# Pacing of the gathered node tiles in a GNN and FFN kernel: more tiles on the gather path, uneven chunk quotas, staged edge loads, and a later consistency check

A Trainium2 kernel in Tile, reviewed for correctness before it was run.

## The reference

~~~python
import numpy as np
import jax
import jax.numpy as jnp
def _softmax(x, axis=-1):
    return jax.nn.softmax(x, axis=axis)
def _gelu(x):
    return jax.nn.gelu(x, approximate=True)
def _silu(x):
    return jax.nn.silu(x)
def _sigmoid(x):
    return jax.nn.sigmoid(x)
def _layernorm(x, axis=-1, eps=1e-05):
    m = jnp.mean(x, axis=axis, keepdims=True)
    v = jnp.var(x, axis=axis, keepdims=True)
    return (x - m) / jnp.sqrt(v + eps)
def _scatter_add(tgt, idx, src, axis=0):
    return tgt.at[idx].add(src)
def _segment_sum(src, seg, n):
    return jax.ops.segment_sum(src, seg, n)
kernel_name = 'mk_gnn_ffn_d1_gnn_r8_8d9202'
def setup_inputs(seed: int=0):
    np.random.seed(seed)
    _w = jnp.asarray
    def _rec_inputs():
        import jax
        import jax.numpy as jnp
        _gk = jax.random.key(seed)
        x = -0.0002117 + 1 * jax.random.normal(jax.random.fold_in(_gk, 1), (6250, 256), jnp.float32)
        _s = jax.random.randint(jax.random.fold_in(_gk, 2), (100000,), 0, 6250, jnp.int32)
        _d = jax.random.randint(jax.random.fold_in(_gk, 3), (100000,), 0, 6250, jnp.int32)
        _loop = jnp.arange(6250, dtype=jnp.int32)
        src = jnp.concatenate([_s, _d, _loop])
        dst = jnp.concatenate([_d, _s, _loop])
        _o = jnp.argsort(dst, stable=True)
        src = src[_o]
        dst = dst[_o]
        return (x, src, dst)
    x, src, dst = _rec_inputs()
    def _L0_gnn_setup():
        import jax, jax.numpy as jnp
        import numpy as np
        key = jax.random.key(seed)
        k0, k1, k2 = jax.random.split(key, 3)
        N, E, C_IN, C_HID = (12500, 200000, 256, 256)
        x = jax.random.normal(k0, (N, C_IN), dtype=jnp.float32)
        edge_index = jax.random.randint(k1, (2, E), 0, N, dtype=jnp.int64)
        W = jax.random.normal(k2, (C_IN, C_HID), dtype=jnp.float32) / np.sqrt(C_IN).astype(np.float32)
        b = jnp.zeros((C_HID,), dtype=jnp.float32)
        prelu_a = jnp.full((C_HID,), 0.25, dtype=jnp.float32)
        return {'x': x, 'edge_index': edge_index, 'k_centers': 7, 'W': W, 'b': b, 'prelu_a': prelu_a}
    _L0_gnn_all = _L0_gnn_setup()
    _L0_gnn_in = {k: v for k, v in _L0_gnn_all.items() if k in ('W', 'b', 'prelu_a')}
    del _L0_gnn_all
    def _L0_ffn_setup():
        import math
        import jax, jax.numpy as jnp
        import numpy as np
        CAPACITY_FACTOR = 1.25
        TOP_K = 2
        LN_EPS = 1e-05
        def _layer_norm(x, gamma, beta):
            mu = jnp.mean(x, axis=-1, keepdims=True)
            var = jnp.var(x, axis=-1, keepdims=True)
            return (x - mu) * jax.lax.rsqrt(var + LN_EPS) * gamma + beta
        key = jax.random.key(seed)
        ks = jax.random.split(key, 4)
        B, S, D, F, E = (8, 512, 256, 512, 8)
        x = jax.random.normal(ks[0], (B, S, D), dtype=jnp.float32)
        Wr = jax.random.normal(ks[1], (D, E), dtype=jnp.float32) / np.sqrt(D)
        br = jnp.zeros((E,), jnp.float32)
        W1 = jax.random.normal(ks[2], (E, D, F), dtype=jnp.float32) / np.sqrt(D)
        b1 = jnp.zeros((E, F), jnp.float32)
        W2 = jax.random.normal(ks[3], (E, F, D), dtype=jnp.float32) / np.sqrt(F)
        b2 = jnp.zeros((E, D), jnp.float32)
        gamma = jnp.ones((D,), jnp.float32)
        beta = jnp.zeros((D,), jnp.float32)
        return {'x': x, 'Wr': Wr, 'br': br, 'W1': W1, 'b1': b1, 'W2': W2, 'b2': b2, 'gamma': gamma, 'beta': beta}
    _L0_ffn_all = _L0_ffn_setup()
    _L0_ffn_in = {k: v for k, v in _L0_ffn_all.items() if k in ('Wr', 'br', 'W1', 'b1', 'W2', 'b2', 'gamma', 'beta')}
    del _L0_ffn_all
    return {'x': x, 'src': src, 'dst': dst, 'L0_gnn_W': _L0_gnn_in['W'], 'L0_gnn_b': _L0_gnn_in['b'], 'L0_gnn_prelu_a': _L0_gnn_in['prelu_a'], 'L0_ffn_Wr': _L0_ffn_in['Wr'], 'L0_ffn_br': _L0_ffn_in['br'], 'L0_ffn_W1': _L0_ffn_in['W1'], 'L0_ffn_b1': _L0_ffn_in['b1'], 'L0_ffn_W2': _L0_ffn_in['W2'], 'L0_ffn_b2': _L0_ffn_in['b2'], 'L0_ffn_gamma': _L0_ffn_in['gamma'], 'L0_ffn_beta': _L0_ffn_in['beta']}
def reference(x, src, dst, L0_gnn_W, L0_gnn_b, L0_gnn_prelu_a, L0_ffn_Wr, L0_ffn_br, L0_ffn_W1, L0_ffn_b1, L0_ffn_W2, L0_ffn_b2, L0_ffn_gamma, L0_ffn_beta):
    import jax
    import jax.numpy as jnp
    def _L0_gnn_ref(x, edge_index, k_centers, W, b, prelu_a):
        import jax, jax.numpy as jnp
        import numpy as np
        N = x.shape[0]
        loop = jnp.arange(N, dtype=edge_index.dtype)
        src = jnp.concatenate([edge_index[0], loop])
        dst = jnp.concatenate([edge_index[1], loop])
        deg = jax.ops.segment_sum(jnp.ones_like(dst, dtype=x.dtype), dst, num_segments=N)
        dinv = jnp.where(deg > 0, jax.lax.rsqrt(deg), jnp.zeros_like(deg))
        norm = dinv[src] * dinv[dst]
        h = x @ W
        out = jax.ops.segment_sum(h[src] * norm[:, None], dst, num_segments=N) + b
        return jnp.where(out > 0, out, prelu_a * out)
    def _L0_ffn_ref(x, Wr, br, W1, b1, W2, b2, gamma, beta):
        import math
        import jax, jax.numpy as jnp
        import numpy as np
        CAPACITY_FACTOR = 1.25
        TOP_K = 2
        LN_EPS = 1e-05
        def _layer_norm(x, gamma, beta):
            mu = jnp.mean(x, axis=-1, keepdims=True)
            var = jnp.var(x, axis=-1, keepdims=True)
            return (x - mu) * jax.lax.rsqrt(var + LN_EPS) * gamma + beta
        B, S, D = x.shape
        E = Wr.shape[1]
        N = B * S
        K = TOP_K
        logits = jnp.mean(x, axis=1) @ Wr + br
        routing_weights = jax.nn.softmax(logits, axis=-1)
        capacity = float(math.ceil(N * CAPACITY_FACTOR / E))
        expected_loads = routing_weights.sum(axis=0) * (N / B)
        scale = jnp.where(expected_loads > capacity, capacity / expected_loads, 1.0)
        routing_weights = jax.nn.softmax(routing_weights * scale, axis=-1)
        rw_tok = jnp.broadcast_to(routing_weights[:, None, :], (B, S, E)).reshape(N, E)
        top_w, top_i = jax.lax.top_k(rw_tok, K)
        top_w = jax.nn.softmax(top_w, axis=-1)
        xf = x.reshape(N, D)
        h = jax.nn.gelu(jnp.einsum('nd,edf->enf', xf, W1) + b1[:, None, :], approximate=False)
        y = jnp.einsum('enf,efd->end', h, W2) + b2[:, None, :]
        w_dense = jnp.zeros((N, E), x.dtype).at[jnp.arange(N)[:, None], top_i].add(top_w)
        out = jnp.einsum('ne,end->nd', w_dense, y).reshape(B, S, D)
        out = _layer_norm(out + x, gamma, beta)
        return out
    edge_index = jnp.stack([src, dst])
    x = x + _L0_gnn_ref(_layernorm(x, axis=-1), edge_index, 7, L0_gnn_W, L0_gnn_b, L0_gnn_prelu_a)
    x = x + _L0_ffn_ref(_layernorm(x, axis=-1)[None], L0_ffn_Wr, L0_ffn_br, L0_ffn_W1, L0_ffn_b1, L0_ffn_W2, L0_ffn_b2, L0_ffn_gamma, L0_ffn_beta)[0]
    return x
_drawn_inputs = setup_inputs
def setup_inputs(seed=0):
    import zlib
    import numpy as np
    out = dict(_drawn_inputs(seed))
    spreads = {'L0_gnn_b': (0.0, 0.1),
     'L0_gnn_prelu_a': (0.25, 0.6),
     'L0_ffn_br': (0.0, 0.1),
     'L0_ffn_b1': (0.0, 0.373),
     'L0_ffn_b2': (0.0, 0.1),
     'L0_ffn_gamma': (1.0, 0.2),
     'L0_ffn_beta': (0.0, 0.1)}
    factors = {'L0_ffn_Wr': 8.0}
    for name, (base, spread) in spreads.items():
        noise = np.random.default_rng([zlib.crc32(name.encode()), seed]).standard_normal(out[name].shape)
        drawn = base * np.exp(spread * noise) if base else spread * noise
        out[name] = jnp.asarray(drawn.astype(out[name].dtype))
    for name, factor in factors.items():
        out[name] = (out[name] * factor).astype(out[name].dtype)
    return out
~~~

## The kernel before

This version passed the check below.

Parts that the change does not touch are left out, as marked.

~~~python
import itertools
import math
from contextlib import ExitStack
import concourse.bass as bass
import concourse.tile as tile
from concourse import mybir
from concourse.bass import ds
from concourse.masks import make_identity
from concourse._compat import with_exitstack
F32 = mybir.dt.float32
BF16 = mybir.dt.bfloat16
F32R = mybir.dt.float32r
F16 = mybir.dt.float16
I32 = mybir.dt.int32
I16 = mybir.dt.int16
AF = mybir.ActivationFunctionType
OP = mybir.AluOpType
AX = mybir.AxisListType
DVE = mybir.EngineType.DVE
SP = mybir.EngineType.SP
ACT = mybir.EngineType.Activation
P = 128
FAR = 16383
LN_EPS = 1e-5
TOP_K = 2
CAPACITY_FACTOR = 1.25
PE = mybir.EngineType.PE
POOL = mybir.EngineType.Pool
# ... lines 29 to 47 left out
):
    nc = tc.nc
    N, D = x.shape
    (E,) = src.shape
    NE, _, FF = w1.shape
    NT = -(-N // P)
    ND = D // P
    NF = FF // P
    NCH = -(-E // P)
    NSB = -(-NCH // P)
    NPAD = NT * P
    NC = -(-NPAD // (2 * P))
    NPR = NC * P
    PK = 2 * NT
    TB = 7
    WP = 5
    WE = 512
    mu = 2.0 * E / N
    spans = [
        (max(0, int(j * mu - 6 * math.sqrt(j * mu))),
         min(WE, P + int(j * mu + 6 * math.sqrt(j * mu)))) for j in range(WP)
    ]
    whole = [(0, WE)] * WP
    assert NT % TB == 0 and D == 2 * P and N % 2 == 0 and PK <= P and E >= WE and NC % WP == 0
    NB_T = NT // TB
    QT = 4
    GC = 36
    GE = GC * P
    GQ = 2
    NQ = GC // GQ
    NGT = (NT - 5) * QT // (NQ + QT)
    NDT = NT - NGT
    G0 = NDT - 1 - NGT * NQ // QT
    assert E >= GE and GC % GQ == 0 and NQ % 2 == 0 and NQ > QT and G0 >= 4
    const = ctx.enter_context(tc.tile_pool(name="const", bufs=1))
    big = ctx.enter_context(tc.tile_pool(name="big", bufs=1))
    main = ExitStack()
    wide = main.enter_context(tc.tile_pool(name="wide", bufs=1))
    ap = main.enter_context(tc.tile_pool(name="ap", bufs=1))
    slots = main.enter_context(tc.tile_pool(name="slots", bufs=1))
    op2 = main.enter_context(tc.tile_pool(name="oh", bufs=2))
    dram = ctx.enter_context(tc.tile_pool(name="dram", bufs=1, space=bass.MemoryType.DRAM))
    def rows_of(i):
        return min(P, N - i * P)
    def node_rows(i):
        r = rows_of(i)
        return [(0, i * P, r)] + ([(r, 0, P - r)] if r < P else [])
    def bcast_row(pool, v, name, eng):
        t = pool.tile([P, v.shape[0]], F32, name=name)
        eng.dma_start(out=t, in_=v.partition_broadcast(P))
        return t
    NW = NC // WP
    WA = 3
    HG = 16
    def unit():
        return op2.tile([P, HG * (P + PK) // 2], F32, name="unit")
    assert HG * (P + PK) // 2 >= WP * P * 2
    HK = NT // 2
    assert NT == 2 * HK + 1
    dinv = big.tile([P, NT], F32, name="dinv")
    rs = big.tile([P, NT], F32, name="rs")
    sc = big.tile([P, NT], F32, name="sc")
    bad_i = big.tile([P, 1], I32, name="bad_i")
    mean2 = big.tile([P, NT], F32, name="mean2")
    rstd2 = big.tile([P, NT], F32, name="rstd2")
    hs_d = dram.tile([NPAD, D], F32, name="hs_d")
    hl_d = dram.tile([NPAD, 2 * D], F32, name="hl_d")
    tot = big.tile([P, 4], F32, name="tot")
    g_src = big.tile([P, NGT, GC], I32, name="g_src")
    g_dst = big.tile([P, NGT, GC], I32, name="g_dst")
    g_neg = g_dst.bitcast(F32)
    g_first = big.tile([P, NGT], F32, name="g_first")
    g_at = big.tile([P, NGT], I32, name="g_at")
    x1_d = dram.tile([NPAD, D], F32, name="x1_d")
    hp2 = [None] * NB_T
    pk_d = dram.tile([NSB * P * P, 2], F32, name="pk_d")
    ident_r = const.tile([P, P], F32R, name="ident_r")
    ident = ident_r.bitcast(F32)
    ident_b = const.tile([P, P], BF16, name="ident_b")
    iota_f = const.tile([P, P], F32, name="iota_f")
    ones = const.tile([P, P], F32, name="ones")
    acc = const.tile([P, D], F32, name="acc")
    back = const.tile([P, NE], F32, name="back")
    iota2 = wide.tile([P, P, 2], BF16, name="iota2")
    keyT = wide.tile([P, NPR], BF16, name="keyT")
    loT = wide.tile([P, NPR], BF16, name="loT")
    early = ap.tile([P, NT * P], F32, name="early", tag="a1")
    room = [0]
    def in_early(words, dtype):
        room[0] += words
        return early[:, room[0] - words : room[0]].bitcast(dtype)
    hk = []
    def h_room(i):
        t = ap.tile([P, NT * P], F32, name="hk", tag=f"a{i}")
        hk.append((i * HK, HK, t[:, : HK * D].rearrange("p (t d) -> p t d", d=D)))
    h_room(0)
    hk2 = wide.tile([P, 1, D], F32, name="hk2")
    def h_at(n, m=1):
        i = min(n // HK, 2)
        return hk[i][2][:, n - i * HK : n - i * HK + m, :]
    order = ExitStack()
    order.enter_context(tc.manual_schedule(engines={PE, DVE, ACT, SP, POOL}))
    with ExitStack() as ph:
        ep = ph.enter_context(tc.tile_pool(name="ep", bufs=1))
        wp = ph.enter_context(tc.tile_pool(name="wp", bufs=1))
        xt_ = ph.enter_context(tc.tile_pool(name="xt_", bufs=2))
        ps_t = ph.enter_context(tc.tile_pool(name="ps_t", bufs=2, space=bass.MemoryType.PSUM))
        ps_h = ph.enter_context(tc.tile_pool(name="ps_h", bufs=2, space=bass.MemoryType.PSUM))
        ps_k = ph.enter_context(tc.tile_pool(name="ps_k", bufs=1, space=bass.MemoryType.PSUM))
        ps_c = ph.enter_context(tc.tile_pool(name="ps_c", bufs=1, space=bass.MemoryType.PSUM))
# ... lines 158 to 160 left out
        edges = slots.tile([P, 2, NSB, P], I32, name="edges", tag="s1")
        def load_edges(t, v, pad, eng):
            if rest:
                nc.gpsimd.memset(t[:, fullb:, :], pad)
            eng.dma_start(
                out=t[:, :fullb, :],
# ... lines 167 to 174 left out
            if rcols:
# ... lines 176 to 178 left out
                )
            return t
        xbs, x_two = {}, [None]
        def x_load(i):
            if i % 2 == 0:
                x_two[0] = slots.tile([P, 2, TB, D], F32, name="xb", tag=f"s{2 + i // 2}")
# ... lines 185 to 195 left out
        w_sb = ep.tile([P, ND, D], F32, name="w_sb")
# ... lines 197 to 201 left out
        NG = NW * P
        g_i = in_early(NG, I32)
        nc.gpsimd.iota(g_i, pattern=[[1, NW], [NW, P]], base=0, channel_multiplier=0)
        g_h = in_early(NG // 2, F16)
        nc.vector.tensor_copy(g_h, g_i)
        mean_m = ep.tile([P, P], F32, name="mean_m")
        nc.vector.memset(mean_m, 1.0 / D)
        ones_b = ep.tile([P, 1], BF16, name="ones_b")
        nc.vector.memset(ones_b, 1.0)
        ident_0 = ep.tile([P, P], F32, name="ident_0")
        make_identity(nc, ident_0)
        q_i = ep.tile([P, NC], I32, name="q_i")
        nc.gpsimd.iota(q_i, pattern=[[2, NC]], base=0, channel_multiplier=2 * NC)
        iota_i = in_early(2 * P, I32).rearrange("p (i t) -> p i t", t=2)
        nc.gpsimd.iota(iota_i, pattern=[[1, P], [0, 2]], base=0, channel_multiplier=0)
        nc.gpsimd.memset(ones, 1.0)
        nc.gpsimd.memset(acc, 0.0)
        nc.gpsimd.memset(mean2[:, NT - 1 :], 0.0)
        nc.gpsimd.memset(rstd2[:, NT - 1 :], 0.0)
        gi = ep.tile([P, 2 * NGT + 1], I32, name="gi")
        nc.gpsimd.iota(gi[:, :NGT], pattern=[[P, NGT]], base=NDT * P, channel_multiplier=0)
        nc.gpsimd.iota(gi[:, NGT : 2 * NGT], pattern=[[-1, NGT]], base=0, channel_multiplier=1)
        nc.gpsimd.iota(gi[:, 2 * NGT :], pattern=[[0, 1]], base=0, channel_multiplier=GC)
        q_f = ep.tile([P, NC], F32, name="q_f")
        nc.vector.tensor_copy(q_f, q_i)
        q_a = ep.tile([P, NC], F32, name="q_a")
        nc.vector.tensor_scalar(q_a, q_f, -1.0, 0.5, op0=OP.mult, op1=OP.add)
        q_n = ep.tile([P, NC], F32, name="q_n")
        nc.vector.tensor_scalar(q_n, q_f, float(NT), None, op0=OP.mult)
        nc.vector.tensor_copy(ident_r, ident_0)
        nc.vector.tensor_copy(ident_b, ident_0)
        nc.vector.tensor_copy(g_first, gi[:, :NGT])
        g_before = ep.tile([P, NGT], F32, name="g_before")
        nc.vector.tensor_scalar(g_before, gi[:, NGT : 2 * NGT], float(NDT), None, op0=OP.is_lt)
        g_part = ep.tile([P, 1], F32, name="g_part")
        nc.vector.tensor_copy(g_part, gi[:, 2 * NGT :])
        nc.vector.tensor_copy(iota_f, iota_i[:, :, 0])
        nc.vector.tensor_copy(iota2, iota_i)
        nc.vector.tensor_scalar(back, iota_f[:, :NE], float(NE), None, op0=OP.subtract)
        base = ep.tile([P, NW, WP], F32, name="base")
        for j in range(WP):
            for wa, wz, (e0, e1) in ((0, NW - 1, spans[j]), (NW - 1, NW, whole[j])):
                nc.gpsimd.memset(
                    base[:, wa:wz, j], e0 + (e1 - e0) / 2.0 if j < WA else float(e0)
                )
        none = ep.tile([P, NC], F32, name="none")
# ... lines 248 to 251 left out
        pw = ps_h.tile([P, 2, D], F32, name="p")
# ... lines 253 to 257 left out
        pcnt = ps_c.tile([P, P], F32, name="pcnt")
        s_f = ep.tile([P, NSB], F32, name="s_f")
# ... lines 260 to 263 left out
        for b in range(NSB):
            cmp_ = cmps[b % 2]
            nc.vector.tensor_scalar(cmp_, g_h, s_f[:, b : b + 1], None, op0=OP.is_gt)
            for w in range(NW):
                nc.tensor.matmul(
                    pcnt[:, w : w + 1], cmp_[:, w * P : (w + 1) * P], ones_b,
                    start=(b == 0 and w == 0), stop=(b == NSB - 1), skip_group_check=True,
                )
        st_f = ep.tile([P, NW], F32, name="st_f")
        st_i = ep.tile([P, NW], I32, name="st_i")
        st_a = ep.tile([P, NW, WP], F32, name="st_a")
        nc.vector.tensor_scalar(st_f, pcnt[:, :NW], 1.0, 0.0, op0=OP.subtract, op1=OP.max)
        nc.vector.tensor_scalar(st_f, st_f, float(P), float(E - WE), op0=OP.mult, op1=OP.min)
        nc.vector.tensor_copy(st_i, st_f)
        pk = slots.tile([P, NSB, P, 2], F32, name="pk", tag="s0")
# ... lines 279 to 294 left out
        nc.vector.tensor_tensor(
            st_a, st_f.unsqueeze(2).to_broadcast([P, NW, WP]), base, OP.add
        )
        turned = {}
        NH = -(-NT // 2)
        def h_step(m, between):
            if m < NH:
                nt = min(2, NT - 2 * m)
                pt = ps_t.tile([P, 2, ND, P], F32, name="pt")
                for t in range(nt):
                    i, at = divmod(2 * m + t, TB)
                    for k in range(ND):
                        nc.tensor.transpose(
                            pt[:, t, k, :], xbs[i][:, at, k * P : (k + 1) * P], ident
                        )
                xT = xt_.tile([P, 2, ND, P], F32, name="xT")
                nc.scalar.copy(xT[:, :nt], pt[:, :nt])
                turned[m] = nt, xT
            between()
            if m > 0:
                nt, xT = turned.pop(m - 1)
                p = ps_h.tile([P, 2, D], F32, name="p")
                for t in range(nt):
# ... lines 318 to 324 left out
        def h_some(n, between=lambda: None):
            for m in itertools.islice(steps, n):
                h_step(m, between)
                n -= 1
            return n == 0
        st = ep.tile([P, NT, 6], F32, name="st")
        def x_stats(i):
            for t in range(TB):
                nc.vector.bn_stats(st[:, i * TB + t, :], xbs[i][:, t, :])
        r_f = ep.tile([P, NC], F32, name="r_f")
        r_i = ep.tile([P, NC], I32, name="r_i")
        junk = in_early(WE // 2, BF16)
        junk_a = in_early(WE // 2, BF16)
        wins, runs = {}, {}
        for w in range(NW):
            wins[w] = in_early(WE, I32)
            nc.gpsimd.indirect_dma_start(
                out=wins[w], out_offset=None, in_=dst.rearrange("(e o) -> e o", o=1),
                in_offset=bass.IndirectOffsetOnAxis(ap=st_i[:, w : w + 1], axis=0),
            )
        def search(w):
            c0 = w * WP
            for j, (e0, e1) in enumerate(spans if w < NW - 1 else whole):
                c = c0 + j
                if j < WA:
# ... lines 350 to 352 left out
                    )
                else:
                    nc.vector.tensor_scalar(
                        junk[:, e0:e1], wins[w][:, e0:e1], q_f[:, c : c + 1], 0.0,
                        op0=OP.is_lt, op1=OP.add, accum_out=r_f[:, c : c + 1],
                    )
            for j0, j1, by in ((WA, WP, 1.0), (0, WA, -0.5)):
                nc.vector.scalar_tensor_tensor(
                    r_i[:, c0 + j0 : c0 + j1], r_f[:, c0 + j0 : c0 + j1], by, st_a[:, w, j0:j1],
                    op0=OP.mult, op1=OP.add,
                )
            runs[w] = unit()[:, : WP * P * 2].rearrange("p (j e f) -> p j e f", j=WP, f=2)
            for j in itertools.chain(range(WA, WP), range(WA)):
                nc.gpsimd.indirect_dma_start(
                    out=runs[w][:, j].rearrange("p e f -> p (e f)"), out_offset=None, in_=pk_d,
                    in_offset=bass.IndirectOffsetOnAxis(ap=r_i[:, c0 + j : c0 + j + 1], axis=0),
                )
        ohs = {}
        def one_hots(u):
            if u * HG >= NDT * P // 2:
                return
            s = slice(u * HG, (u + 1) * HG)
            pair = []
            at, room_ = 0, unit().bitcast(BF16)
            for v, m in ((loT, P), (keyT, PK)):
                oh = room_[:, at : at + HG * m].rearrange("p (q m t) -> p q m t", m=m, t=2)
                at += HG * m
                nc.vector.tensor_tensor(
                    oh,
                    iota2[:, :m, :].unsqueeze(1).to_broadcast([P, HG // 2, m, 2]),
                    v[:, s].rearrange("p (q t) -> p q t", t=2).unsqueeze(2)
                    .to_broadcast([P, HG // 2, m, 2]),
                    OP.is_equal,
                )
                pair.append(oh)
            ohs[u] = pair
        ev = slots.tile([P, NPR, 2], BF16, name="ev", tag=f"s{NB_T - 1}")
        kts = {}
        def keys(w):
            key = kts[w] = wp.tile([P, WP, P], BF16, name="key")
            s = slice(w * WP, (w + 1) * WP)
            nc.vector.tensor_tensor(
                key, runs[w][:, :, :, 0], q_n[:, s].unsqueeze(2).to_broadcast([P, WP, P]),
                OP.subtract,
            )
        def turn_keys(w):
            key = kts.pop(w)
            s = slice(w * WP, (w + 1) * WP)
            lo = runs[w].rearrange("p j e f -> p j (e f)").bitcast(BF16)
            lo = lo.rearrange("p j (e f) -> p j e f", f=4)
            pks = [ps_k.tile([P, WP, P], BF16, name=f"pk{i}") for i in range(2)]
# ... lines 404 to 438 left out
        dm = ep.tile([P, NT], F32, name="dm")
        va = ep.tile([P, NT], F32, name="va")
        for w in range(NW):
# ... lines 442 to 445 left out
            if w + 4 == NB_T:
# ... lines 447 to 449 left out
                nc.vector.scalar_tensor_tensor(va, va, 1.0 / D, dm, op0=OP.mult, op1=OP.add)
                nc.vector.tensor_scalar(va, va, LN_EPS, None, op0=OP.add)
                nc.scalar.activation(rs, va, AF.Sqrt)
                nc.vector.reciprocal(rs, rs)
            h_some(2 if w + 1 < NW else 1)
            key_hots(w)
        pdeg = pcnt[:, NW : NW + NT]
        for n in range(NT):
            nc.tensor.matmul(
# ... lines 459 to 462 left out
        deg = ep.tile([P, NT], F32, name="deg")
# ... lines 464 to 467 left out
        def parts(n):
            i, t = divmod(n, TB)
            if t == 0:
                hp2[i] = slots.tile([P, TB, 2, D], F32R, name=f"hp{i}", tag=f"s{i}")
# ... lines 472 to 487 left out
        pto = ps_h.tile([P, 2, D], F32, name="p")
        nc.tensor.matmul(pto[:NT, 0, :P], deg, ones, start=True, stop=True)
        tto = ep.tile([P, P], F32, name="tto")
        nc.scalar.copy(tto[:NT], pto[:NT, 0, :P])
        nc.tensor.matmul(pto[:, 1, :NGT], tto[:NT], g_before[:NT], start=True, stop=True)
        g_s = ep.tile([P, NGT], F32, name="g_s")
        nc.vector.tensor_tensor(g_s, pto[:, 1, :NGT], g_first, OP.subtract)
        nc.vector.tensor_scalar(g_s, g_s, 0.0, float(E - GE), op0=OP.max, op1=OP.min)
        nc.vector.tensor_scalar(g_at, g_s, g_part, None, op0=OP.add)
        nc.vector.tensor_reduce(tot[:, 3:4], deg[:, NDT:], AX.X, OP.add)
        nc.vector.tensor_reduce(tot[:, 0:1], deg, AX.X, OP.add)
    with main:
# ... lines 500 to 502 left out
        wr_sb = const.tile([P, ND, NE], F32, name="wr_sb")
        nc.sync.dma_start(out=wr_sb, in_=wr.rearrange("(k p) e -> p k e", p=P))
        np_ = main.enter_context(tc.tile_pool(name="np", bufs=3))
        sp_ = main.enter_context(tc.tile_pool(name="sp", bufs=2))
        gp = main.enter_context(tc.tile_pool(name="gp", bufs=6))
        og = main.enter_context(tc.tile_pool(name="og", bufs=2))
        ps_g = main.enter_context(tc.tile_pool(name="ps_g", bufs=1, space=bass.MemoryType.PSUM))
        ps_a = main.enter_context(tc.tile_pool(name="ps_a", bufs=4, space=bass.MemoryType.PSUM))
        ps_o = main.enter_context(tc.tile_pool(name="ps_o", bufs=3, space=bass.MemoryType.PSUM))
        BG = 4
        NBG = P // 2 // BG
        NHG = P // 2 // HG
        NBH = HG // BG
        tiles, pouts, xs, x1s = {}, {}, {}, {}
        def counts(n, b):
            if n >= NDT:
                return
            if b == 0:
                tiles[n] = ap.tile([P, NT, P], F32R, name="a_t", tag=f"a{n % 2}")
            pa = ps_a.tile([P, BG, 2, NT], F32, name="pa")
            for i in range(BG):
                w = n * (P // 2) + b * BG + i
                oh_lo, oh_key = ohs[w // HG]
                q, t = divmod(w % HG, 2)
                nc.tensor.matmul(
                    pa[:, i].rearrange("p j h -> p (j h)"), oh_lo[:, q, :, t],
# ... lines 529 to 537 left out
        def sums(n, h0, h1):
            if h0 == 0:
                pouts[n] = ps_o.tile([P, 2, D], F32, name="po")
            for h in range(h0, h1):
                g = (n + 1 + h) % NT
                nc.tensor.matmul(
                    pouts[n].rearrange("p k d -> p (k d)"), tiles[n][:, g, :],
                    hp2[g // TB][:, g % TB].rearrange("p k d -> p (k d)"),
                    start=(h == 0), stop=(h == NT - 1),
                )
        def load(n, name="xs"):
            xs[n] = np_.tile([P, D], F32, name=name, bufs=3 if name == "xs" else 1)
            for p0, r0, r in node_rows(n):
                nc.sync.dma_start(out=xs[n][p0 : p0 + r, :], in_=x[r0 : r0 + r, :])
        def node(n):
            x1 = sp_.tile([P, D], F32, name="x1")
            x1s[n] = x1
            nc.scalar.copy(x1, pouts[n][:, 0, :])
            nc.vector.tensor_tensor(x1, x1, pouts[n][:, 1, :], OP.add)
            nc.vector.scalar_tensor_tensor(
                x1, x1, dinv[:, n : n + 1], b_bc, op0=OP.mult, op1=OP.add
            )
            low = sp_.tile([P, D], F32, name="low")
            nc.vector.scalar_tensor_tensor(low, x1, 0.0, a_bc, op0=OP.min, op1=OP.mult)
            nc.vector.scalar_tensor_tensor(x1, x1, 0.0, low, op0=OP.max, op1=OP.add)
            nc.vector.tensor_tensor(x1, x1, xs.pop(n), OP.add)
            nc.sync.dma_start(out=x1_d[n * P : (n + 1) * P, :], in_=x1)
        def stat(n):
            x1 = x1s.pop(n)
            st = np_.tile([P, 6], F32, name="st2")
            mv = np_.tile([P, 2], F32, name="mv2")
# ... lines 569 to 576 left out
            nc.vector.scalar_tensor_tensor(
                acc[:r], x1[:r], rs[:r], acc[:r], op0=OP.mult, op1=OP.add
            )
        def g_edges():
            for v, t in ((src, g_src), (dst, g_dst)):
                for g in range(NGT):
                    nc.gpsimd.indirect_dma_start(
                        out=t[:, g, :], out_offset=None, in_=v.rearrange("(e o) -> e o", o=1),
                        in_offset=bass.IndirectOffsetOnAxis(ap=g_at[:, g : g + 1], axis=0),
                    )
        def g_check():
            nc.vector.scalar_tensor_tensor(
                g_neg, g_dst, -1.0, g_first.unsqueeze(2).to_broadcast([P, NGT, GC]),
                op0=OP.mult, op1=OP.add,
            )
            least = np_.tile([P, 1], F32, name="least", bufs=1)
            nc.vector.tensor_reduce(least, keyT, AX.X, OP.min)
            nc.vector.tensor_scalar(tot[:, 1:2], least, 0.0, None, op0=OP.is_lt)
            some = gp.tile([P, 2 * D], F32R, name="rows").bitcast(F32)[:, : NGT * GC]
            flat = g_neg.rearrange("p g c -> p (g c)")
            nc.vector.tensor_scalar(some, flat, 0.5, None, op0=OP.is_lt)
            nc.vector.scalar_tensor_tensor(
                some, flat, 0.5 - P, some, op0=OP.is_gt, op1=OP.mult
            )
            nc.vector.tensor_reduce(tot[:, 2:3], some, AX.X, OP.add)
            nc.vector.tensor_tensor(tot[:, 2:3], tot[:, 3:4], tot[:, 2:3], OP.subtract)
            pt = ps_g.tile([P, 2, D], F32, name="pg")[:, 0, :3]
            nc.tensor.matmul(pt, ones, tot[:, :3], start=True, stop=True)
            bad_f = np_.tile([P, 3], F32, name="bad_f", bufs=1)
            nc.vector.tensor_scalar(
                bad_f[:, 0:1], pt[:, 0:1], float(E + NPAD), None, op0=OP.not_equal
            )
            nc.vector.scalar_tensor_tensor(
                bad_f[:, 0:1], pt[:, 1:2], 0.5, bad_f[:, 0:1], op0=OP.is_gt, op1=OP.max
            )
            nc.vector.scalar_tensor_tensor(
                bad_f[:, 0:1], pt[:, 2:3], float(NGT * P), bad_f[:, 0:1],
                op0=OP.not_equal, op1=OP.max,
            )
            nc.vector.tensor_copy(bad_i, bad_f[:, 0:1])
        g_rows, g_hots, g_put = {}, {}, itertools.count()
        def fetch(n):
            for j in itertools.islice(g_put, n):
                if j < NGT * GC:
                    g_rows[j] = gp.tile([P, 2 * D], F32R, name="rows")
                    nc.gpsimd.indirect_dma_start(
                        out=g_rows[j], out_offset=None, in_=hl_d,
                        in_offset=bass.IndirectOffsetOnAxis(
                            ap=g_src[:, j // GC, j % GC : j % GC + 1], axis=0
                        ),
                    )
        def g_hot(j0):
            if not 0 <= j0 < NGT * GC:
                return
            oh = g_hots[j0] = og.tile([P, GQ, P], F32R, name="oh_g")
            for i in range(GQ):
                g, c = divmod(j0 + i, GC)
                nc.scalar.activation(oh[:, i, :], iota_f, AF.Abs, bias=g_neg[:, g, c : c + 1])
            nc.scalar.activation(oh, oh.bitcast(F32), AF.Relu, scale=-1.0, bias=1.0)
        def g_sums(j0):
            if not 0 <= j0 < NGT * GC:
                return
            n = NDT + j0 // GC
            if j0 % GC == 0:
                pouts[n] = ps_g.tile([P, 2, D], F32, name="pg")
                nc.tensor.matmul(
                    pouts[n].rearrange("p k d -> p (k d)"), ident_r,
                    hp2[n // TB][:, n % TB].rearrange("p k d -> p (k d)"),
                    start=True, stop=False,
                )
            oh = g_hots.pop(j0)
            for i in range(GQ):
                nc.tensor.matmul(
                    pouts[n].rearrange("p k d -> p (k d)"), oh[:, i, :], g_rows.pop(j0 + i),
                    start=False, stop=((j0 + i) % GC == GC - 1),
                )
            fetch(GQ)
        for n in range(3):
            load(n)
        def keep(i):
# ... lines 657 to 686 left out
        for c in range(NHG):
            counts_of(1, c)
            one_hots(NHG + 2 + c) if c < 3 else None
        g_edges()
        assert NHG == QT
        for n in range(1, NDT):
            for c in range(NHG):
                q = (n - G0) * NHG + c
                g_hot(q * GQ)
                one_hots((n + 1) * NHG + c + 1)
                for b in range(NBH):
                    counts(n + 1, c * NBH + b)
                sums(n, c * NT // NHG, (c + 1) * NT // NHG)
                done, since = divmod(q, NQ)
                done += NDT - 1
                if since == 0 and NDT <= done < NT:
                    node(done)
                if c == 1 and n > 0:
                    node(n - 1)
                    if n + 2 < NDT:
                        load(n + 2)
                if c == 2:
                    own(n)
                if since == 2 and NDT <= done < NT:
                    stat(done)
                if since == NQ - QT and NDT - 1 <= done < NT - 1:
                    load(done + 1, "xg")
                if c == 3 and n > 0:
                    stat(n - 1)
                g_sums(q * GQ)
            if n == G0 - 2:
                g_check()
                fetch(6)
        node(NDT - 1)
        stat(NDT - 1)
        order.close()
    TN = 4
    AH = 3
    rest = NT % TN or TN
    groups = [(0, rest)] + [(t0, TN) for t0 in range(rest, NT, TN)]
    late = ctx.enter_context(tc.tile_pool(name="late", bufs=1))
    hp = ctx.enter_context(tc.tile_pool(name="hp", bufs=2))
    xp = ctx.enter_context(tc.tile_pool(name="xp", bufs=AH + 3))
    w1_sb = late.tile([P, TOP_K, ND, FF], F32, name="w1_sb")
    w2_sb = late.tile([P, TOP_K, NF, D], F32, name="w2_sb")
    b1_sb = late.tile([P, TOP_K, NF], F32, name="b1_sb")
    b2_sb = late.tile([P, D], F32, name="b2_sb")
    b2_t = late.tile([P, TOP_K, D], F32, name="b2_t")
    topw = late.tile([P, TOP_K], F32, name="topw")
    b1_r = late.tile([NE * NF, P], F32, name="b1_r")
    b1T = late.tile([P, NE * NF], F32, name="b1T")
    ahead = {}
    def take(i):
        yt = xp.tile([P, TN, D], F32, name="yt")
        xt = xp.tile([P, TN, D], F32, name="xt")
        xT = hp.tile([P, ND, TN * P], F32, name="xT2", bufs=AH + 1)
# ... lines 743 to 750 left out
    def turn(i, ps_x, eng):
        t0, nt = groups[i]
        yt, xT, xt = ahead[i]
        px = ps_x.tile([P, ND, TN, P], F32, name="px")
# ... lines 755 to 764 left out
    def biases(i):
        _, nt = groups[i]
        yt, _, xt = ahead[i]
        nc.gpsimd.tensor_tensor(
            yt[:, :nt, :], yt[:, :nt, :], b2_sb.unsqueeze(1).to_broadcast([P, nt, D]), OP.add
        )
        nc.gpsimd.tensor_tensor(
            xt[:, :nt, :], xt[:, :nt, :], beta_bc.unsqueeze(1).to_broadcast([P, nt, D]), OP.add
        )
    with ExitStack() as ph:
        ph.enter_context(tc.manual_schedule(engines={PE, DVE, ACT, SP, POOL}))
        ps_x = ph.enter_context(tc.tile_pool(name="ps_x", bufs=2, space=bass.MemoryType.PSUM))
# ... lines 777 to 781 left out
        def route(rp, ps_r, beside, turns):
            junk = rp.tile([P, NT], F32, name="junk")
            mrs = rp.tile([P, 1], F32, name="mrs")
# ... lines 785 to 787 left out
            acc_c = rp.tile([P, D], F32, name="acc_c")
            nc.vector.tensor_scalar(acc_c, acc, mrs, None, op0=OP.subtract)
            pm = ps_r.tile([P, ND], F32, name="pm")
# ... lines 791 to 795 left out
            mean_b = rp.tile([P, ND, P], F32, name="mean_b")
            nc.vector.tensor_copy(mean_b, pm.unsqueeze(2).to_broadcast([P, ND, P]))
            plog = ps_r.tile([P, NE], F32, name="plog")
            for k in range(ND):
# ... lines 800 to 803 left out
            def col(name):
                return rp.tile([P, 1], F32, name=name)
            def row(name):
                return rp.tile([P, NE], F32, name=name)
# ... lines 808 to 816 left out
            m2, m2n, s2 = col("m2"), col("m2n"), col("s2")
            nc.vector.tensor_reduce(m2, rw, AX.X, OP.max)
            nc.vector.tensor_scalar(m2n, m2, -1.0, None, op0=OP.mult)
            nc.scalar.activation(ex, rw, AF.Exp, bias=m2n, accum_out=s2)
# ... lines 821 to 823 left out
            topi_i = rp.tile([P, TOP_K], I32, name="topi_i")
            pick = row("pick")
            first = [col("i0"), col("i1")]
            for k in range(TOP_K):
                nc.vector.tensor_reduce(topw[:, k : k + 1], rw, AX.X, OP.max)
                nc.vector.scalar_tensor_tensor(
                    pick, rw, topw[:, k : k + 1], back, op0=OP.is_equal, op1=OP.mult
# ... lines 831 to 864 left out
        def otherwise():
            bad = nc.values_load(bad_i[0:1, 0:1], min_val=0, max_val=1)
            with tc.For_i(0, bad), ExitStack() as ph:
                fp = ph.enter_context(tc.tile_pool(name="fp", bufs=1))
                ps_f = ph.enter_context(tc.tile_pool(name="ps_f", bufs=1, space=bass.MemoryType.PSUM))
                NCF = E // P
                left = E - NCF * P
                NTF = N // P
                deg_f = fp.tile([P, NT], F32, name="deg_f")
                nc.vector.memset(deg_f, 1.0)
                wf = fp.tile([P, ND, D], F32, name="wf")
# ... lines 876 to 878 left out
                total = fp.tile([P, NT, D], F32, name="total")
                def of_chunk(v, c, pad, name):
                    t = fp.tile([P, 1], I32, name=name)
                    if c is None:
# ... lines 883 to 885 left out
                        )
                    else:
                        nc.sync.dma_start(
                            out=t,
                            in_=v[: NCF * P].rearrange("(c p) -> p c", p=P)[:, ds(c, 1)],
                        )
                    return t
                def degrees(c):
                    d_i = of_chunk(dst, c, FAR, "d_i")
                    h_i = fp.tile([P, 1], I32, name="h_i")
                    nc.vector.tensor_scalar(h_i, d_i, 7, None, op0=OP.arith_shift_right)
                    l_i = fp.tile([P, 1], I32, name="l_i")
                    nc.vector.tensor_scalar(l_i, d_i, P - 1, None, op0=OP.bitwise_and)
                    hl_f = fp.tile([P, 2], F32, name="hl_f")
                    nc.vector.tensor_copy(hl_f[:, 0:1], h_i)
                    nc.vector.tensor_copy(hl_f[:, 1:2], l_i)
                    oh_h = fp.tile([P, NT], F32, name="oh_h")
                    nc.vector.tensor_scalar(oh_h, iota_f[:, :NT], hl_f[:, 0:1], None, op0=OP.is_equal)
                    oh_l = fp.tile([P, P], F32, name="oh_l")
                    nc.vector.tensor_scalar(oh_l, iota_f, hl_f[:, 1:2], None, op0=OP.is_equal)
                    pd = ps_f.tile([P, D], F32, name="pg")[:, :NT]
                    nc.tensor.matmul(pd, oh_l, oh_h, start=True, stop=True)
                    nc.vector.tensor_tensor(deg_f, deg_f, pd, OP.add)
                def tile_of(v, t):
                    if t is None:
                        return v[NTF * P : min(N, v.shape[0]), :]
                    return (
                        v[: NTF * P, :].rearrange("(t p) d -> p t d", p=P)[:, ds(t, 1), :]
                        .rearrange("p o d -> p (o d)")
                    )
                def col(v, t):
                    return v[:, NTF:] if t is None else v[:, ds(t, 1)]
                def layernorm_of(v, mean, rstd):
                    st = fp.tile([P, 6], F32, name="st_o")
                    mv = fp.tile([P, 2], F32, name="mv_o")
# ... lines 921 to 926 left out
                def x_of(t):
                    xo = fp.tile([P, D], F32, name="xo")
                    if t is None:
                        nc.vector.memset(xo, 0.0)
                        nc.sync.dma_start(out=xo[: N - NTF * P, :], in_=tile_of(x, t))
                    else:
                        nc.sync.dma_start(out=xo, in_=tile_of(x, t))
                    return xo
                def scaled_h(t):
                    xo = x_of(t)
                    mo = fp.tile([P, 1], F32, name="mo")
                    ro = fp.tile([P, 1], F32, name="ro")
                    layernorm_of(xo, mo, ro)
                    nc.vector.tensor_scalar(xo, xo, mo, ro, op0=OP.subtract, op1=OP.mult)
                    pt = ps_f.tile([P, ND, P], F32, name="pt_o")
                    for k in range(ND):
                        nc.tensor.transpose(pt[:, k, :], xo[:, k * P : (k + 1) * P], ident)
                    xT = fp.tile([P, ND, P], F32, name="xT_o")
                    nc.vector.tensor_copy(xT, pt)
                    ph_ = ps_f.tile([P, D], F32, name="pg")
# ... lines 947 to 950 left out
                    ho = fp.tile([P, D], F32, name="ho")
# ... lines 952 to 960 left out
                def messages(c):
                    s_i2 = of_chunk(src, c, 0, "s_i2")
                    d_i2 = of_chunk(dst, c, FAR, "d_i2")
                    g_f = fp.tile([P, D], F32, name="g_f")
# ... lines 965 to 968 left out
                    d_f = fp.tile([P, 1], F32, name="d_f")
                    nc.vector.tensor_copy(d_f, d_i2)
                    with tc.For_i(0, NT) as t:
                        oh_d = fp.tile([P, P], F32, name="oh_d")
                        nc.vector.tensor_scalar(oh_d, iota_f, d_f, None, op0=OP.is_equal)
                        nc.vector.tensor_scalar(d_f, d_f, float(P), None, op0=OP.subtract)
                        pg = ps_f.tile([P, D], F32, name="pg")
# ... lines 976 to 978 left out
                def first_out(t):
# ... lines 980 to 983 left out
                    vo = fp.tile([P, D], F32, name="vo")
# ... lines 985 to 987 left out
                    lo = fp.tile([P, D], F32, name="lo_o")
# ... lines 989 to 991 left out
                    mo = fp.tile([P, 1], F32, name="mo2")
                    ro = fp.tile([P, 1], F32, name="ro2")
# ... lines 994 to 1002 left out
                    else:
                        nc.sync.dma_start(out=tile_of(x1_d, t), in_=vo)
                def over(n, some, rest_):
                    with tc.For_i(0, n) as i:
                        some(i)
# ... lines 1008 to 1020 left out
        with ExitStack() as once:
            rp = once.enter_context(tc.tile_pool(name="rp", bufs=1))
            ps_r = once.enter_context(
                tc.tile_pool(name="ps_r", bufs=1, space=bass.MemoryType.PSUM)
            )
            dry = rp.tile([P, 1], F32, name="dry")
            nc.scalar.activation(dry, ones[:, 0:1], AF.Exp)
            def beside():
                pb1 = ps_r.tile([P, NE * NF], F32, name="pb1")
# ... lines 1030 to 1051 left out
    with ExitStack() as ph:
        op_ = ph.enter_context(tc.tile_pool(name="op", bufs=3))
        ps_x = ph.enter_context(tc.tile_pool(name="ps_y", bufs=1, space=bass.MemoryType.PSUM))
        ps_1 = ph.enter_context(tc.tile_pool(name="ps_1", bufs=3, space=bass.MemoryType.PSUM))
        ps_2 = ph.enter_context(tc.tile_pool(name="ps_2", bufs=3, space=bass.MemoryType.PSUM))
        hTs = {}
        def layer_1(i):
# ... lines 1059 to 1061 left out
            hT = hTs[i] = hp.tile([P, TOP_K, NF, TN * P], F32, name="hT")
            for e in range(TOP_K):
                for f in range(NF):
                    p1 = ps_1.tile([P, TN * P], F32, name="p1")
# ... lines 1066 to 1073 left out
        def layer_2(i):
# ... lines 1075 to 1077 left out
            st = op_.tile([P, TN, 6], F32, name="st3")
            mv = op_.tile([P, TN, 2], F32, name="mv3")
            rs = op_.tile([P, TN], F32, name="rs3")
            for t in range(nt):
                n = t0 + t
                r = rows_of(n)
                p2 = ps_2.tile([P, D], F32, name="p2")
# ... lines 1085 to 1114 left out
_INS = [
# ... lines 1116 to 1118 left out
def kernel(**inputs):
# ... lines 1120 to 1126 left out
    for name in _INS:
        a = _np.ascontiguousarray(inputs[name])
        arrays[f"in_{name}_dram"] = a
        args.append(
            nc.dram_tensor(
# ... lines 1132 to 1135 left out
    args.append(
        nc.dram_tensor("out_0_dram", x.shape, _mybir.dt.from_np(x.dtype), kind="ExternalOutput").ap()
# ... lines 1138 to 1143 left out
~~~

## The change

The change moves two more destination tiles from the one-hot count path to the gather path. A gathered tile now takes 14 quarter-steps in place of 18, with its 36 edge chunks spread two or three per step. The edge windows are fetched three tiles ahead and turned to float one tile at a time, so the start of the loop no longer waits for all of them. The consistency check moves near the end of the loop and borrows the `low` and `po` slots, and the reciprocal of the first layernorm's deviation is taken one window later.

~~~diff
--- before.py
+++ after.py
@@ -72,14 +72,14 @@
     NB_T = NT // TB
     QT = 4
     GC = 36
     GE = GC * P
-    GQ = 2
-    NQ = GC // GQ
-    NGT = (NT - 5) * QT // (NQ + QT)
+    NQ = 14
+    NGT = (NT - 4) * QT // (NQ + QT)
     NDT = NT - NGT
-    G0 = NDT - 1 - NGT * NQ // QT
-    assert E >= GE and GC % GQ == 0 and NQ % 2 == 0 and NQ > QT and G0 >= 4
+    G0 = NDT - -(-NGT * NQ // QT)
+    GM = -(-GC // NQ)
+    assert E >= GE and NQ > QT and G0 >= 2
     const = ctx.enter_context(tc.tile_pool(name="const", bufs=1))
     big = ctx.enter_context(tc.tile_pool(name="big", bufs=1))
     main = ExitStack()
     wide = main.enter_context(tc.tile_pool(name="wide", bufs=1))
@@ -449,8 +449,9 @@
                 nc.vector.scalar_tensor_tensor(dm, dm, 0.25, dm, op0=OP.mult, op1=OP.mult)
                 nc.vector.scalar_tensor_tensor(va, va, 1.0 / D, dm, op0=OP.mult, op1=OP.add)
                 nc.vector.tensor_scalar(va, va, LN_EPS, None, op0=OP.add)
                 nc.scalar.activation(rs, va, AF.Sqrt)
+            if w + 1 == NW:
                 nc.vector.reciprocal(rs, rs)
             h_some(2 if w + 1 < NW else 1)
             key_hots(w)
         pdeg = pcnt[:, NW : NW + NT]
@@ -576,32 +577,36 @@
             nc.vector.reciprocal(rs[:r], rs[:r])
             nc.vector.scalar_tensor_tensor(
                 acc[:r], x1[:r], rs[:r], acc[:r], op0=OP.mult, op1=OP.add
             )
-        def g_edges():
+        def g_edges(g):
+            if g >= NGT:
+                return
             for v, t in ((src, g_src), (dst, g_dst)):
-                for g in range(NGT):
-                    nc.gpsimd.indirect_dma_start(
-                        out=t[:, g, :], out_offset=None, in_=v.rearrange("(e o) -> e o", o=1),
-                        in_offset=bass.IndirectOffsetOnAxis(ap=g_at[:, g : g + 1], axis=0),
-                    )
+                nc.gpsimd.indirect_dma_start(
+                    out=t[:, g, :], out_offset=None, in_=v.rearrange("(e o) -> e o", o=1),
+                    in_offset=bass.IndirectOffsetOnAxis(ap=g_at[:, g : g + 1], axis=0),
+                )
+        def g_less(g):
+            if g >= NGT:
+                return
+            nc.vector.scalar_tensor_tensor(
+                g_neg[:, g, :], g_dst[:, g, :], -1.0,
+                g_first[:, g : g + 1].to_broadcast([P, GC]), op0=OP.mult, op1=OP.add,
+            )
         def g_check():
-            nc.vector.scalar_tensor_tensor(
-                g_neg, g_dst, -1.0, g_first.unsqueeze(2).to_broadcast([P, NGT, GC]),
-                op0=OP.mult, op1=OP.add,
-            )
             least = np_.tile([P, 1], F32, name="least", bufs=1)
             nc.vector.tensor_reduce(least, keyT, AX.X, OP.min)
             nc.vector.tensor_scalar(tot[:, 1:2], least, 0.0, None, op0=OP.is_lt)
-            some = gp.tile([P, 2 * D], F32R, name="rows").bitcast(F32)[:, : NGT * GC]
+            some = sp_.tile([P, D], F32, name="low").bitcast(BF16)[:, : NGT * GC]
             flat = g_neg.rearrange("p g c -> p (g c)")
             nc.vector.tensor_scalar(some, flat, 0.5, None, op0=OP.is_lt)
             nc.vector.scalar_tensor_tensor(
                 some, flat, 0.5 - P, some, op0=OP.is_gt, op1=OP.mult
             )
             nc.vector.tensor_reduce(tot[:, 2:3], some, AX.X, OP.add)
             nc.vector.tensor_tensor(tot[:, 2:3], tot[:, 3:4], tot[:, 2:3], OP.subtract)
-            pt = ps_g.tile([P, 2, D], F32, name="pg")[:, 0, :3]
+            pt = ps_o.tile([P, 2, D], F32, name="po")[:, 0, :3]
             nc.tensor.matmul(pt, ones, tot[:, :3], start=True, stop=True)
             bad_f = np_.tile([P, 3], F32, name="bad_f", bufs=1)
             nc.vector.tensor_scalar(
                 bad_f[:, 0:1], pt[:, 0:1], float(E + NPAD), None, op0=OP.not_equal
@@ -624,34 +629,39 @@
                         in_offset=bass.IndirectOffsetOnAxis(
                             ap=g_src[:, j // GC, j % GC : j % GC + 1], axis=0
                         ),
                     )
-        def g_hot(j0):
-            if not 0 <= j0 < NGT * GC:
+        def g_chunks(q):
+            g, r = divmod(q, NQ)
+            return g, range(r * GC // NQ, (r + 1) * GC // NQ) if 0 <= g < NGT else ()
+        def g_hot(q):
+            g, chunks = g_chunks(q)
+            if not chunks:
                 return
-            oh = g_hots[j0] = og.tile([P, GQ, P], F32R, name="oh_g")
-            for i in range(GQ):
-                g, c = divmod(j0 + i, GC)
+            oh = g_hots[q] = og.tile([P, GM, P], F32R, name="oh_g")
+            for i, c in enumerate(chunks):
                 nc.scalar.activation(oh[:, i, :], iota_f, AF.Abs, bias=g_neg[:, g, c : c + 1])
+            oh = oh[:, : len(chunks), :]
             nc.scalar.activation(oh, oh.bitcast(F32), AF.Relu, scale=-1.0, bias=1.0)
-        def g_sums(j0):
-            if not 0 <= j0 < NGT * GC:
+        def g_sums(q):
+            g, chunks = g_chunks(q)
+            if not chunks:
                 return
-            n = NDT + j0 // GC
-            if j0 % GC == 0:
+            n = NDT + g
+            if chunks[0] == 0:
                 pouts[n] = ps_g.tile([P, 2, D], F32, name="pg")
                 nc.tensor.matmul(
                     pouts[n].rearrange("p k d -> p (k d)"), ident_r,
                     hp2[n // TB][:, n % TB].rearrange("p k d -> p (k d)"),
                     start=True, stop=False,
                 )
-            oh = g_hots.pop(j0)
-            for i in range(GQ):
+            oh = g_hots.pop(q)
+            for i, c in enumerate(chunks):
                 nc.tensor.matmul(
-                    pouts[n].rearrange("p k d -> p (k d)"), oh[:, i, :], g_rows.pop(j0 + i),
-                    start=False, stop=((j0 + i) % GC == GC - 1),
-                )
-            fetch(GQ)
+                    pouts[n].rearrange("p k d -> p (k d)"), oh[:, i, :],
+                    g_rows.pop(g * GC + c), start=False, stop=(c == GC - 1),
+                )
+            fetch(len(chunks))
         for n in range(3):
             load(n)
         def keep(i):
             nc.sync.dma_start(
@@ -686,14 +696,15 @@
         sums(0, summed, NT)
         for c in range(NHG):
             counts_of(1, c)
             one_hots(NHG + 2 + c) if c < 3 else None
-        g_edges()
+        for g in range(3):
+            g_edges(g)
         assert NHG == QT
         for n in range(1, NDT):
             for c in range(NHG):
                 q = (n - G0) * NHG + c
-                g_hot(q * GQ)
+                g_hot(q)
                 one_hots((n + 1) * NHG + c + 1)
                 for b in range(NBH):
                     counts(n + 1, c * NBH + b)
                 sums(n, c * NT // NHG, (c + 1) * NT // NHG)
@@ -712,13 +723,22 @@
                 if since == NQ - QT and NDT - 1 <= done < NT - 1:
                     load(done + 1, "xg")
                 if c == 3 and n > 0:
                     stat(n - 1)
-                g_sums(q * GQ)
-            if n == G0 - 2:
+                g_sums(q)
+                if since == 1 and q > 0:
+                    g_edges(q // NQ + 3)
+                if since == 9 and q > 0:
+                    g_less(q // NQ + 3)
+            if n == max(G0 - 2, 1):
+                for g in range(3):
+                    g_less(g)
+                fetch(6)
+            if n == NDT - 3:
                 g_check()
-                fetch(6)
         node(NDT - 1)
+        if since < 2:
+            stat(done)
         stat(NDT - 1)
         order.close()
     TN = 4
     AH = 3
~~~

## The check

The check is the build for the chip, then a run in the instruction-level simulator with its race detector on. The run must end, and the outputs must be finite and agree with the reference within bounds. The ways it can end:

A. it passes
B. a data race: two accesses to the same memory (SBUF, PSUM or DRAM) that nothing orders, a PSUM bank conflict among them
C. a semaphore race: a wait that different increments can meet, or an increment or clear that is not ordered with a wait and can change what the wait sees
D. deadlock or hang: instructions wait on each other for ever, whether the build finds the cycle, the simulator stops, or the run times out
E. NaN or inf turns up in an output or on the way
F. wrong values: finite, but they differ from the reference by more than the check allows
G. a read of memory that was never written or still holds another tile's data, or an access out of bounds
H. the build refuses the kernel: no space, an operand or instruction that the hardware rules do not allow, or a check of the builder such as low-precision accumulation
I. the chip stops the program with an error

## The review, before the run

**Sizes.** N=6250 gives NT=49 and E=206250. With `NQ = 14`, `NGT = (49-4)*4//18 = 10`, `NDT = 39`, `G0 = 39 - ceil(140/4) = 4` and `GM = 3`. All asserts hold.

**Trip count of the gather pipeline: least trusted.** The loop runs n = 1..38 with `q = (n - G0) * NHG + c`, so q goes from -12 to 34*4+3 = 139. The gather needs exactly NGT*NQ = 140 steps, 0..139. Every chunk is therefore summed, and tile 48's last matmul (`stop=(c == GC - 1)`) falls at q=139.

Evacuation comes one step after a tile ends: `if since == 0 and NDT <= done < NT: node(done)`, with `done = q//14 + 38`. Tile 39 is evacuated at q=14 and tile 47 at q=126. Tile 48 would need q=140, which does not exist.

After the loop come `node(NDT - 1)`, which is tile 38, then `if since < 2: stat(done)`, then `stat(NDT - 1)`. At that point since=13 and done=47, so the new guard does nothing. It covers one or two spare steps, but no call covers an exact fit. Nothing evacuates `pouts[48]`.

The old numbers had slack. NGT=8, NQ=18 and NDT=41 gave 144 gather steps and a last q of 147, so `node(48)` ran at q=144 and `stat(48)` at q=146.

**Consequences.**
- `x1_d[6144:6272]` is written in the main path only by `node(48)`, and that call is missing.
- `mean2` and `rstd2` keep their zero memset in column 48, and `acc` lacks that tile.
- The last group, tiles 45..48, later loads `x1_d`. The simulator fills unwritten memory with NaN, and NaN times a zero `rstd2` is still NaN. Output rows 6144..6249 then carry NaN, through the residual as well.

**Does the fallback rescue it?** `g_check` compares total degree, key signs, and edges found in the windows against `NGT * P`. These depend on `deg`, `keyT` and `g_neg`, all complete here. So `bad_i` is 0, and the fallback that rewrites `x1_d` runs zero trips.

**Checked and found safe.**
- Chunk ranges `r*36//14` tile 0..35 with no gap, at most 3 per step, matching `GM`.
- `rows`: six are prefetched, and each step pops k and fetches k, so six slots suffice.
- Edge windows: 0..2 are loaded before the loop; g=3..9 load at q=1,15,..,85 and are negated at q=9,..,93. Each precedes its first `g_hot` and its first `fetch`.
- `g_neg` overwrites `g_dst` in place, element for element at equal width, as before.
- `pg` has one slot. `node(done)` at since=0 precedes the next `g_sums` allocation in program order.
- `g_check` at n=36 takes a `po` slot with only `pouts[36]` live among three. `some` needs 360 bf16 of 512, holds only 0 and 1, and is reduced into fp32.
- `x1` has at most two live tiles, whether the gathered node falls at c=0 or c=2.
- `xg`: each load at since=10 is consumed at the next since=0, except tile 48's, which is never read.
- `rs`: Sqrt is at w=3 and the reciprocal at w=4, the last of NW=5 windows. The visible uses come after the loop.
- PSUM stays at 4+3+1 banks.

**SBUF space.** The main phase grows by about 1.6 KiB per partition, from `oh_g` and the edge tables. A count of visible tiles gives about 210,240 bytes before the omitted row broadcasts. The Trainium skill's page "SBUF — State Buffer" puts the usable room near 208 KiB, 212,992 bytes. Two broadcasts of 1 KiB fit and three would not, so a build refusal stays possible.

**Symptom.** The root is a read of DRAM that was never written. With NaN fill it should show as NaN in the loaded rows or the output. A direct report of the unwritten read is the next likeliest.

A 3%, B 2%, C 1%, D 3%, E 47%, F 9%, G 25%, H 9%, I 1%.

Forecast: E.

## The result

The version produced NaN or inf.

~~~text
NonfiniteError: x1_d_88 has 32768 nan elements, 25%
~~~

## The repair

A later version passed the same check. Against the failing version:

~~~diff
--- before.py
+++ after.py
@@ -70,19 +70,19 @@
     whole = [(0, WE)] * WP
     assert NT % TB == 0 and D == 2 * P and N % 2 == 0 and PK <= P and E >= WE and NC % WP == 0
     NB_T = NT // TB
     QT = 4
     GC = 36
     GE = GC * P
     NQ = 14
     NGT = (NT - 4) * QT // (NQ + QT)
     NDT = NT - NGT
-    G0 = NDT - -(-NGT * NQ // QT)
+    G0 = NDT - 1 - -(-NGT * NQ // QT)
     GM = -(-GC // NQ)
     assert E >= GE and NQ > QT and G0 >= 2
     const = ctx.enter_context(tc.tile_pool(name="const", bufs=1))
     big = ctx.enter_context(tc.tile_pool(name="big", bufs=1))
     main = ExitStack()
     wide = main.enter_context(tc.tile_pool(name="wide", bufs=1))
     ap = main.enter_context(tc.tile_pool(name="ap", bufs=1))
     slots = main.enter_context(tc.tile_pool(name="slots", bufs=1))
     op2 = main.enter_context(tc.tile_pool(name="oh", bufs=2))
~~~

## Why

**The fault.** The gather pipeline runs one step short. Its first step is set by `G0 = NDT - -(-NGT * NQ // QT)`. With N=6250, NT=49, and `NQ = 14`, this gives NGT=10, NDT=39, and G0 = 39 - 35 = 4.

The loop `for n in range(1, NDT)` ends at n=38, c=3, where `q = (n - G0) * NHG + c` is 34*4+3 = 139. Ten gathered tiles of 14 steps fill q = 0..139 exactly, so all chunks are summed. A tile is evacuated one step after its last sum, by `if since == 0 and NDT <= done < NT:` and `node(done)`, with `done = q // 14 + 38`. Tile 47 goes at q=126. Tile 48 needs q=140, which is never reached.

After the loop, `since` is 13 and `done` is 47. `node(NDT - 1)` is tile 38, and `if since < 2:` is false. That guard serves a schedule with one or two spare steps. The ceiling division leaves none here, because 10*14 is a multiple of 4.

**From there to the message.** In the printed code, the normal-path store to `x1_d` is `nc.sync.dma_start(out=x1_d[n * P : (n + 1) * P, :], in_=x1)` in `node`. Tiles 0..37 come from `node(n - 1)`, 38 from the call after the loop, and 39..47 from the pipeline. Only rows 6144..6271 stay unwritten.

The message fits: 32768 is 128*256, one whole tile, padding rows included. It is 2% of all of `x1_d`, but 25% of 131072 = 4*128*256, a load of four tiles. With `TN = 4` and `rest` = 1, the last group is tiles 45..48. The simulator's NaN fill of unwritten memory is thus met at the load, ahead of any output.

The fallback also stores to `x1_d`, but it runs only when `bad_i` is set. `g_check` tests degrees, key signs and the edges inside the windows. None of these depends on whether a tile was evacuated.

**The repair.** One line changes: `G0 = NDT - 1 - -(-NGT * NQ // QT)`. Now G0=3 and q runs from -8 to 143.
- At q=140 (n=38, c=0), `done` is 48 and `since` is 0, so `node(48)` runs.
- At q=142, `stat(48)` runs and adds the tile to `acc`.
- The other new steps are empty: at q=140..143 `g_chunks` gives g=10, which is not below NGT.
- The early work still precedes its use: `max(G0 - 2, 1)` is 1, and q=0 falls at n=3.

This cures the fault. The missing store is issued, and the version passed the same check. The version before the change also kept the lost term: `G0 = NDT - 1 - NGT * NQ // QT` would give 3 for the new numbers too.

**Not involved.** The repair leaves the chunk split in `g_chunks`, the staged `g_edges` and `g_less`, the moved `g_check`, its `low` and `po` slots, and the later reciprocal as they were. The guard `if since < 2:` also stays; with `since` = 3 at the end it does nothing.

**Not settled.** The message names no rows, and the lines that load `x1_d` are left out, so tile 48 and the last group follow from counting. Whether the missing share of `acc` would have changed the chosen experts is not run.

## On a chip

Yes, by the code: `node(48)` and `stat(48)` are never issued, so output rows 6144..6249 would be built on whatever `x1_d` happened to hold, and `acc`, which feeds the routing, would lack 106 nodes. The fallback would not run, since `bad_i` does not test for this. Nothing shown says what unwritten DRAM holds on a chip, so NaN there is not certain, but the rows would not be the computed ones; not run.

## The review in hindsight

The review named the cause and the letter. The deciding step was to compare the last q of the loop with the q at which the last tile is evacuated, and not only with the number of sums: "Tile 48 would need q=140, which does not exist." It then read the values left in `since` and `done` after the loop and found that the guard was false. Doing the same count on the old numbers, where q ended at 147, showed that the spare steps had gone.

It also closed the one way out by showing that `bad_i` stays 0. Its account of the symptom, NaN in the loaded rows or the output, fits the message, which names the DRAM tile.

Its doubt about SBUF space did not come true: the version was built and ran as far as the NaN report. That doubt was stated with its numbers and kept low.

## What to carry to other kernels

When a software pipeline written as one flat step counter is given new quotas, count the trips to the last evacuation and the last statistics, not only to the last sum. A start index counted back by a bare ceiling division leaves no spare step when the division comes out even, so work that trails by one step can be dropped without any error in the build. Read every guard after the loop with the values its variables really hold at the end, the exact-fit case included.
